# Clearing of the layer-1 expert dispatch buffers in DRAM before the token scatter

A Trainium2 kernel in raw Bass, reviewed for correctness before it was run.

## The reference

~~~python
import numpy as np
import jax
import jax.numpy as jnp
def _softmax(x, axis=-1):
    return jax.nn.softmax(x, axis=axis)
def _gelu(x):
    return jax.nn.gelu(x, approximate=True)
def _silu(x):
    return jax.nn.silu(x)
def _sigmoid(x):
    return jax.nn.sigmoid(x)
def _layernorm(x, axis=-1, eps=1e-05):
    m = jnp.mean(x, axis=axis, keepdims=True)
    v = jnp.var(x, axis=axis, keepdims=True)
    return (x - m) / jnp.sqrt(v + eps)
def _scatter_add(tgt, idx, src, axis=0):
    return tgt.at[idx].add(src)
def _segment_sum(src, seg, n):
    return jax.ops.segment_sum(src, seg, n)
kernel_name = 'mk_xattn_ffn_d2_seqx_r4_4ac187'
def setup_inputs(seed: int=0):
    np.random.seed(seed)
    _w = jnp.asarray
    def _rec_inputs():
        import jax
        import jax.numpy as jnp
        _rk = jax.random.key(seed)
        x = -0.0001033 + 0.9999 * jax.random.normal(jax.random.fold_in(_rk, 1), (4, 1024, 256), jnp.float32)
        _lenS = 1024 - jax.random.randint(jax.random.fold_in(_rk, 7), (4,), 0, max(1, 1024 // 4) + 1, jnp.int32)
        _lenS2 = 64 - jax.random.randint(jax.random.fold_in(_rk, 8), (4,), 0, max(1, 64 // 4) + 1, jnp.int32)
        _ctx_1024P = jax.random.normal(jax.random.fold_in(_rk, 11), (4, 16, 256), jnp.float32)
        _ctx_1024c = jax.random.dirichlet(jax.random.fold_in(_rk, 511), 0.3 * jnp.ones((16,), jnp.float32), (4, 64))
        _ctx_1024t = jnp.einsum('bsk,bkd->bsd', _ctx_1024c, _ctx_1024P)
        _ctx_1024t = _ctx_1024t * jax.lax.rsqrt(jnp.mean(jnp.square(_ctx_1024t)) + 1e-12) * 0.953939
        ctx_1024 = -0.000292821 + 1.00034 * (_ctx_1024t + 0.3 * jax.random.normal(jax.random.fold_in(_rk, 611), (4, 64, 256), jnp.float32))
        return (x, ctx_1024)
    x, ctx_1024 = _rec_inputs()
    def _L0_xattn_setup():
        import jax, jax.numpy as jnp
        import numpy as np
        from jax import lax
        B, T, F = (32, 128, 256)
        CONV_UNITS = 512
        SHORT_UNITS = 512
        RATE = 4
        key = jax.random.key(seed)
        k1, k2, k3 = jax.random.split(key, 3)
        inputs = jax.random.normal(k1, (B, T, F), dtype=jnp.float32)
        memory = jax.random.normal(k2, (B, CONV_UNITS + SHORT_UNITS, F), dtype=jnp.float32)
        conv_w = jax.random.normal(k3, (RATE, F, F), dtype=jnp.float32) * 0.02
        conv_b = jnp.zeros((F,), dtype=jnp.float32)
        return {'inputs': inputs, 'memory': memory, 'conv_w': conv_w, 'conv_b': conv_b, 'conv_units': CONV_UNITS, 'short_units': SHORT_UNITS, 'rate': RATE}
    _L0_xattn_all = _L0_xattn_setup()
    _L0_xattn_in = {k: v for k, v in _L0_xattn_all.items() if k in ('conv_w', 'conv_b')}
    del _L0_xattn_all
    def _L0_ffn_setup():
        import jax, jax.numpy as jnp
        import numpy as np
        E = 8
        K = 2
        key = jax.random.key(seed)
        ks = jax.random.split(key, 8)
        B, T, d = (4, 512, 256)
        h = 4 * d // E
        s = 0.02
        X = jax.random.normal(ks[0], (B, T, d), jnp.float32)
        routing_W = jax.random.normal(ks[1], (E, d), jnp.float32) * s
        expert_bias = jnp.zeros((E,), jnp.float32)
        sW1 = jax.random.normal(ks[2], (d, h), jnp.float32) * s
        sb1 = jnp.zeros((h,), jnp.float32)
        sW2 = jax.random.normal(ks[3], (h, d), jnp.float32) * s
        sb2 = jnp.zeros((d,), jnp.float32)
        rW1 = jax.random.normal(ks[4], (E, d, h), jnp.float32) * s
        rb1 = jnp.zeros((E, h), jnp.float32)
        rW2 = jax.random.normal(ks[5], (E, h, d), jnp.float32) * s
        rb2 = jnp.zeros((E, d), jnp.float32)
        return dict(X=X, routing_W=routing_W, expert_bias=expert_bias, sW1=sW1, sb1=sb1, sW2=sW2, sb2=sb2, rW1=rW1, rb1=rb1, rW2=rW2, rb2=rb2)
    _L0_ffn_all = _L0_ffn_setup()
    _L0_ffn_in = {k: v for k, v in _L0_ffn_all.items() if k in ('routing_W', 'expert_bias', 'sW1', 'sb1', 'sW2', 'sb2', 'rW1', 'rb1', 'rW2', 'rb2')}
    del _L0_ffn_all
    def _L1_xattn_setup():
        import jax, jax.numpy as jnp
        import numpy as np
        NUM_HEADS = 16
        KEY_SIZE = 64
        VALUE_SIZE = 64
        MODEL_SIZE = 256
        B, S, D = (2, 512, 256)
        def _vs_init(key, shape):
            fan_in = shape[0]
            stddev = np.sqrt(1.0 / fan_in) / 0.8796256610342398
            return stddev * jax.random.truncated_normal(key, -2.0, 2.0, shape, dtype=jnp.float32)
        key = jax.random.key(seed)
        ks = jax.random.split(key, 7)
        query = jax.random.normal(ks[0], (B, S, D), dtype=jnp.float32)
        k_in = jax.random.normal(ks[1], (B, S, D), dtype=jnp.float32)
        v_in = jax.random.normal(ks[2], (B, S, D), dtype=jnp.float32)
        Wq = _vs_init(ks[3], (D, NUM_HEADS * KEY_SIZE))
        Wk = _vs_init(ks[4], (D, NUM_HEADS * KEY_SIZE))
        Wv = _vs_init(ks[5], (D, NUM_HEADS * VALUE_SIZE))
        Wo = _vs_init(ks[6], (NUM_HEADS * VALUE_SIZE, MODEL_SIZE))
        bq = jnp.zeros((NUM_HEADS * KEY_SIZE,), jnp.float32)
        bk = jnp.zeros((NUM_HEADS * KEY_SIZE,), jnp.float32)
        bv = jnp.zeros((NUM_HEADS * VALUE_SIZE,), jnp.float32)
        bo = jnp.zeros((MODEL_SIZE,), jnp.float32)
        return {'query': query, 'key': k_in, 'value': v_in, 'Wq': Wq, 'bq': bq, 'Wk': Wk, 'bk': bk, 'Wv': Wv, 'bv': bv, 'Wo': Wo, 'bo': bo}
    _L1_xattn_all = _L1_xattn_setup()
    _L1_xattn_in = {k: v for k, v in _L1_xattn_all.items() if k in ('Wq', 'bq', 'Wk', 'bk', 'Wv', 'bv', 'Wo', 'bo')}
    del _L1_xattn_all
    def _L1_ffn_setup():
        import jax, jax.numpy as jnp
        import numpy as np
        DIM = 256
        NUM_EXPERTS = 8
        TOP_K = 2
        HIDDEN = int(DIM * 1.5)
        key = jax.random.key(seed)
        k_x, k_r, k_w1, k_w2, k_w3 = jax.random.split(key, 5)
        B, T = (2, 1024)
        s_in = 1.0 / np.sqrt(DIM)
        s_h = 1.0 / np.sqrt(HIDDEN)
        return {'x': jax.random.normal(k_x, (B, T, DIM), dtype=jnp.float32), 'Wr': jax.random.uniform(k_r, (DIM, NUM_EXPERTS), minval=-s_in, maxval=s_in, dtype=jnp.float32), 'W1': jax.random.uniform(k_w1, (NUM_EXPERTS, DIM, HIDDEN), minval=-s_in, maxval=s_in, dtype=jnp.float32), 'W2': jax.random.uniform(k_w2, (NUM_EXPERTS, HIDDEN, DIM), minval=-s_h, maxval=s_h, dtype=jnp.float32), 'W3': jax.random.uniform(k_w3, (NUM_EXPERTS, DIM, HIDDEN), minval=-s_in, maxval=s_in, dtype=jnp.float32)}
    _L1_ffn_all = _L1_ffn_setup()
    _L1_ffn_in = {k: v for k, v in _L1_ffn_all.items() if k in ('Wr', 'W1', 'W2', 'W3')}
    del _L1_ffn_all
    return {'x': x, 'ctx_1024': ctx_1024, 'L0_xattn_conv_w': _L0_xattn_in['conv_w'], 'L0_xattn_conv_b': _L0_xattn_in['conv_b'], 'L0_ffn_routing_W': _L0_ffn_in['routing_W'], 'L0_ffn_expert_bias': _L0_ffn_in['expert_bias'], 'L0_ffn_sW1': _L0_ffn_in['sW1'], 'L0_ffn_sb1': _L0_ffn_in['sb1'], 'L0_ffn_sW2': _L0_ffn_in['sW2'], 'L0_ffn_sb2': _L0_ffn_in['sb2'], 'L0_ffn_rW1': _L0_ffn_in['rW1'], 'L0_ffn_rb1': _L0_ffn_in['rb1'], 'L0_ffn_rW2': _L0_ffn_in['rW2'], 'L0_ffn_rb2': _L0_ffn_in['rb2'], 'L1_xattn_Wq': _L1_xattn_in['Wq'], 'L1_xattn_bq': _L1_xattn_in['bq'], 'L1_xattn_Wk': _L1_xattn_in['Wk'], 'L1_xattn_bk': _L1_xattn_in['bk'], 'L1_xattn_Wv': _L1_xattn_in['Wv'], 'L1_xattn_bv': _L1_xattn_in['bv'], 'L1_xattn_Wo': _L1_xattn_in['Wo'], 'L1_xattn_bo': _L1_xattn_in['bo'], 'L1_ffn_Wr': _L1_ffn_in['Wr'], 'L1_ffn_W1': _L1_ffn_in['W1'], 'L1_ffn_W2': _L1_ffn_in['W2'], 'L1_ffn_W3': _L1_ffn_in['W3']}
def reference(x, ctx_1024, L0_xattn_conv_w, L0_xattn_conv_b, L0_ffn_routing_W, L0_ffn_expert_bias, L0_ffn_sW1, L0_ffn_sb1, L0_ffn_sW2, L0_ffn_sb2, L0_ffn_rW1, L0_ffn_rb1, L0_ffn_rW2, L0_ffn_rb2, L1_xattn_Wq, L1_xattn_bq, L1_xattn_Wk, L1_xattn_bk, L1_xattn_Wv, L1_xattn_bv, L1_xattn_Wo, L1_xattn_bo, L1_ffn_Wr, L1_ffn_W1, L1_ffn_W2, L1_ffn_W3):
    import jax
    import jax.numpy as jnp
    def _L0_xattn_ref(inputs, memory, conv_w, conv_b, conv_units, short_units, rate):
        import jax, jax.numpy as jnp
        import numpy as np
        from jax import lax
        B, T, F = (32, 128, 256)
        CONV_UNITS = 512
        SHORT_UNITS = 512
        RATE = 4
        b, t, f = inputs.shape
        conv_mem = memory[:, :conv_units]
        short_mem = memory[:, -short_units:]
        old_memory = short_mem[:, :t]
        compression = lax.conv_general_dilated(old_memory, conv_w, window_strides=(rate,), padding='VALID', dimension_numbers=('NWC', 'WIO', 'NWC')) + conv_b
        tc = compression.shape[1]
        new_short = jnp.concatenate([short_mem[:, t:], inputs], axis=1)
        new_conv = jnp.concatenate([conv_mem[:, tc:], compression], axis=1)
        return jnp.concatenate([new_conv, new_short], axis=1)
    def _L0_ffn_ref(X, routing_W, expert_bias, sW1, sb1, sW2, sb2, rW1, rb1, rW2, rb2):
        import jax, jax.numpy as jnp
        import numpy as np
        E = 8
        K = 2
        B, T, d = X.shape
        shared = jax.nn.silu(X @ sW1 + sb1) @ sW2 + sb2
        logits = jnp.einsum('btd,ed->bte', X, routing_W) + expert_bias
        activation = jnp.sqrt(jax.nn.softplus(logits))
        top_vals, top_idx = jax.lax.top_k(activation, K)
        combine = jnp.sum(jax.nn.one_hot(top_idx, E, dtype=X.dtype) * top_vals[..., None], axis=-2)
        Xf = X.reshape(-1, d)
        cf = combine.reshape(-1, E)
        hdn = jax.nn.silu(jnp.einsum('nd,edh->enh', Xf, rW1) + rb1[:, None, :])
        y = jnp.einsum('enh,ehd->end', hdn, rW2) + rb2[:, None, :]
        routed = jnp.einsum('ne,end->nd', cf, y).reshape(B, T, d)
        return shared + routed
    def _L1_xattn_ref(query, key, value, Wq, bq, Wk, bk, Wv, bv, Wo, bo):
        import jax, jax.numpy as jnp
        import numpy as np
        NUM_HEADS = 16
        KEY_SIZE = 64
        VALUE_SIZE = 64
        MODEL_SIZE = 256
        B, S, D = (2, 512, 256)
        def _vs_init(key, shape):
            fan_in = shape[0]
            stddev = np.sqrt(1.0 / fan_in) / 0.8796256610342398
            return stddev * jax.random.truncated_normal(key, -2.0, 2.0, shape, dtype=jnp.float32)
        b, s, _ = query.shape
        q = (query @ Wq + bq).reshape(b, s, NUM_HEADS, KEY_SIZE)
        k = (key @ Wk + bk).reshape(b, key.shape[1], NUM_HEADS, KEY_SIZE)
        v = (value @ Wv + bv).reshape(b, value.shape[1], NUM_HEADS, VALUE_SIZE)
        logits = jnp.einsum('bshd,bShd->bhsS', q, k) / np.sqrt(KEY_SIZE).astype(np.float32)
        weights = jax.nn.softmax(logits, axis=-1)
        attn = jnp.einsum('bhsS,bShd->bshd', weights, v).reshape(b, s, NUM_HEADS * VALUE_SIZE)
        return attn @ Wo + bo
    def _L1_ffn_ref(x, Wr, W1, W2, W3):
        import jax, jax.numpy as jnp
        import numpy as np
        DIM = 256
        NUM_EXPERTS = 8
        TOP_K = 2
        HIDDEN = int(DIM * 1.5)
        B, T, C = x.shape
        xf = x.reshape(-1, C)
        gate_logits = xf @ Wr
        w, idx = jax.lax.top_k(gate_logits, TOP_K)
        w = jax.nn.softmax(w, axis=-1)
        comb = jnp.sum(w[:, :, None] * jax.nn.one_hot(idx, NUM_EXPERTS, dtype=w.dtype), axis=1)
        h = jnp.einsum('nc,ech->neh', xf, W1)
        g = jnp.einsum('nc,ech->neh', xf, W3)
        y = jnp.einsum('neh,ehc->nec', jax.nn.silu(h) * g, W2)
        out = jnp.einsum('nec,ne->nc', y, comb)
        return out.reshape(B, T, C)
    x = x + _L0_xattn_ref(ctx_1024, _layernorm(x, axis=-1), L0_xattn_conv_w, L0_xattn_conv_b, 512, 512, 4)
    x = x + _L0_ffn_ref(_layernorm(x, axis=-1), L0_ffn_routing_W, L0_ffn_expert_bias, L0_ffn_sW1, L0_ffn_sb1, L0_ffn_sW2, L0_ffn_sb2, L0_ffn_rW1, L0_ffn_rb1, L0_ffn_rW2, L0_ffn_rb2)
    x = x + _L1_xattn_ref(_layernorm(x, axis=-1), ctx_1024, ctx_1024, L1_xattn_Wq, L1_xattn_bq, L1_xattn_Wk, L1_xattn_bk, L1_xattn_Wv, L1_xattn_bv, L1_xattn_Wo, L1_xattn_bo)
    x = x + _L1_ffn_ref(_layernorm(x, axis=-1), L1_ffn_Wr, L1_ffn_W1, L1_ffn_W2, L1_ffn_W3)
    return x
_drawn_inputs = setup_inputs
def setup_inputs(seed=0):
    import zlib
    import numpy as np
    out = dict(_drawn_inputs(seed))
    spreads = {'L0_xattn_conv_b': (0.0, 0.8),
     'L0_ffn_expert_bias': (0.0, 0.1),
     'L0_ffn_sb1': (0.0, 0.8),
     'L0_ffn_sb2': (0.0, 0.1),
     'L0_ffn_rb1': (0.0, 0.685),
     'L0_ffn_rb2': (0.0, 0.1),
     'L1_xattn_bq': (0.0, 0.462),
     'L1_xattn_bk': (0.0, 0.8),
     'L1_xattn_bv': (0.0, 0.1),
     'L1_xattn_bo': (0.0, 0.1)}
    factors = {}
    for name, (base, spread) in spreads.items():
        noise = np.random.default_rng([zlib.crc32(name.encode()), seed]).standard_normal(out[name].shape)
        drawn = base * np.exp(spread * noise) if base else spread * noise
        out[name] = jnp.asarray(drawn.astype(out[name].dtype))
    for name, factor in factors.items():
        out[name] = (out[name] * factor).astype(out[name].dtype)
    return out
~~~

## The kernel before

This version passed the check below.

Parts that the change does not touch are left out, as marked.

~~~python
from contextlib import ExitStack
import numpy as np
import concourse.bass as bass
from concourse import mybir
F32 = mybir.dt.float32
F32R = mybir.dt.float32r
BF16 = mybir.dt.bfloat16
I32 = mybir.dt.int32
ALU = mybir.AluOpType
ACT = mybir.ActivationFunctionType
AX = mybir.AxisListType
P = 128
NB, T, D = 4, 1024, 256
DC = D // P
S = 64
TILES = NB * T // P
BT = T // P
BATCHES = ((0, 1, 2), (3,))
GROUPS = len(BATCHES)
G0 = [g[0] * BT for g in BATCHES]
GT = [len(g) * BT for g in BATCHES]
GM = max(GT)
E = 8
E9 = E + 1
H0, H1 = 128, 384
QT = 4
QN = QT * P
QUADS = TILES // QT
UNITS = QUADS * E9
HC1 = H1 // P
XW = 260
SLOTS = [2 * n + E for n in GT]
SLOT0 = [sum(SLOTS[:g]) for g in range(GROUPS)]
SM = max(SLOTS)
SA = sum(SLOTS)
NHEAD, DH = 16, 64
PAIRS = NHEAD // 2
HK = NHEAD * S
CONV = 512
RATE = 4
DEEP = 3
EPS = 1e-5
SMALL = 5
REST = 6
MAGIC = 1597463007.0
def build(nc, x, ctx_in, conv_w, conv_b, rout_w, rout_b, sw1, sb1, sw2, sb2, rw1, rb1, rw2, rb2,
          wq, bq, wk, bk, wv, bv, wo, bo, wr, w1, w2, w3, out):
    st = ExitStack()
    with st:
        st.enter_context(nc.allow_non_contiguous_dma(reason="bias columns and router weights, small"))
        def sb(name, shape, dt=F32, stack=st):
            return stack.enter_context(nc.sbuf_tensor(name, shape, dt))
        def sem(name):
            return st.enter_context(nc.semaphore(name))
        X = sb("X", [P, TILES, D])
        crow = sb("crow", [65, 2 * D + P])
        zero4 = sb("zero4", [P, XW])
        def carve(mem, at, n, pattern=None, **k):
            v = mem[:, at:at + n]
# ... lines 60 to 74 left out
        L = sb("L", [P, TILES, E])
        oh1, oh2, wk1, wk2 = (sb(n, [P, TILES, E]) for n in ("oh1", "oh2", "wk1", "wk2"))
        m1, m2, hot = (sb(n, [P, TILES]) for n in ("m1", "m2", "hot"))
        M = sb("M", [P, E * GM], BF16)
        segm = sb("segm", [P, GROUPS, E * GM])
        thr = sb("thr", [P, GM])
        slotno = sb("slotno", [P, SM])
# ... lines 82 to 96 left out
        C = sb("C", [S, D], stack=s1)[:, :]
# ... lines 98 to 107 left out
        CT = sb("CT", [P, 2, D], stack=s1)[:, :, :]
        U = sb("U", [P, 2, D], stack=s1)[:, :, :]
        UT = sb("UT", [P, DC, NB * S], stack=s1)[:, :, :]
# ... lines 111 to 121 left out
        sel = sb("sel", [2 * E9, E9, P], F32R, s2)
        cf = sb("cf", [P, TILES, 2 * E9], F32R, s2)
        cfq = [sb(f"cfq{k}", [2 * E9, QN], F32R, s2) for k in range(2)]
        xh, xl = (sb(n, [P, QUADS, DC, QN], F32R, s2) for n in ("xh", "xl"))
        hsl = [sb(f"hsl{k}", [P, QN], stack=s2) for k in range(2)]
        hg = [sb(f"hg{k}", [P, QN], stack=s2) for k in range(2)]
        hh = [sb(f"hh{k}", [P, QN], F32R, s2) for k in range(2)]
        hl = [sb(f"hl{k}", [P, QN], F32R, s2) for k in range(2)]
        s2.close()
        N = [None, sb("N1", [P, GT[1], XW])]
        B = sb("B", [P, 4096])
        s3 = ExitStack()
        Ah, Al, Vh, Vl = [], [], [], []
        for k in range(2):
            for lst, n, shape in ((Ah, "Ah", [P, DC, HK]), (Al, "Al", [P, DC, HK]), (Vh, "Vh", [P, PAIRS, D]), (Vl, "Vl", [P, PAIRS, D])):
                lst.append(sb(f"{n}{k}", shape, F32R, s3))
        vraw = B[:, 0:2048].rearrange("p (m n) -> p m n", m=4)
        def pieces(v, k):
            v = v[k][:, :, :]
            return v.rearrange("p c (m n) -> p (c m) n", n=512) if v.shape[1] == DC else v.rearrange("p (m c) n -> p m (c n)", c=2)
        cb = [sb(f"cb{k}", [2, HK], F32R, s3) for k in range(2)]
        pr = [sb(f"pr{k}", [P, HK], stack=s3)[:, :] for k in range(2)]
        prh, prl = (sb(n, [P, HK], F32R, s3) for n in ("prh", "prl"))
        xn_a = [sb(f"xna{k}", [P, D], stack=s3)[:, :] for k in range(2)]
        xah, xal = ([sb(f"{n}{k}", [P, DC, P], F32R, s3) for k in range(2)] for n in ("xah", "xal"))
        N[0] = sb("N0g", [P, GT[0], XW], stack=s3)
        s3.close()
        w13l = sb("w13l", [P, DC, E, 2 * H1], F32R)
        w2_sb = sb("w2_sb", [P, HC1, E, D])
        w13h = sb("w13h", [P, DC, E, 2 * H1], F32R)
        xs = [carve(B, XW * k, XW) for k in range(4)]
        xTh, xTl = ([sb(f"{n}{k}", [P, DC, P], F32R) for k in range(2)] for n in ("xTh", "xTl"))
        hs = [carve(B, 1552 + H1 * k, H1) for k in range(2)]
        hT = [carve(B, 2320 + H1 * k, H1, "p (c n) -> p c n", c=HC1) for k in range(2)]
        ys = [carve(B, 3088 + 256 * k, 256) for k in range(2)]
        wcol = carve(B, 3600, 4)
        xnT4 = [carve(B, 1024 * k, 1024, "p (c n) -> p c n", c=DC) for k in range(2)]
        tot = carve(B, 0, E * GM)
        inc = carve(B, 256, E * GM)
        cmp = carve(B, 2048, SM * E)
        lgT = [B[0:E, 2560 + 512 * k:3072 + 512 * k] for k in range(2)]
        psum = st.enter_context(nc.psum_tensor("psum", [P, 8, 512], F32))
        bank = [psum[:, k, :] for k in range(8)]
        XS = [nc.dram_tensor(f"xs_dram{g}", [SLOTS[g] * P, XW], F32).ap() for g in range(GROUPS)]
        YS = [nc.dram_tensor(f"ys_dram{g}", [SLOTS[g] * P, D], F32).ap() for g in range(GROUPS)]
        AD = nc.dram_tensor("a_dram", [NB, P, DC, HK], F32).ap()
        VD = nc.dram_tensor("vw_dram", [NB, P, PAIRS, D], F32).ap()
        WD = nc.dram_tensor("w13_dram", [DC, P, E, 2 * H1], F32).ap()
        CD = nc.dram_tensor("c_dram", [NB, 2, HK], F32).ap()
        names = """consts ctx_in u_in x_in0 x_in1 x_in2 x_in3 s_in0 s_in1 s_in2 s_in3 qk_in wd_in w_in0 w_in1 w_in2 w_in3 w_hi w_lop w_lod vo_in small_in rest_in cw_in l0_in l1_in zeroed
            u_norm ut_p ut_sb c_p c_sb s_norm c_put0 c_put1 c_put2 c_put3 x_sum
            pre_t pre_ts wqt_p wqt_sb k_p k_sb v_p v_sb a_p vw_p st_sb st_out00 st_out01 st_out02 st_out10 st_out11 st_out12 st_out20 st_out21 st_out22 st_out30 st_out31 st_out32
            c2_p c2_c c2_t c2_h c2_l c2_out
            l_ro l_sel l_w l_b2h l_b2 l_xn l_tp l_xh l_xl l_lg l_lt l_lgt l_cf l_cft l_cfa l_cfd
            l_cfq l_bc l_h l_hs l_hg l_hh l_hl l_y l_xu
            n_r t_p xt_a xt_d ro_p ro_sb ro_t
            spa spd r_m r_pt rout sc1 sc2
            xs_in0 xs_in1 xs_in2 xs_in3 e_tp e_xt e_xl e_h e_g e_hs e_hg e_htp e_ht e_y e_ys e_st0 e_st1
            a_in v_in av_ld cb_in0 cb_in1 av_h av_l a_xn a_tp a_xh a_xl a_lg a_sub a_ex a_sm a_pn a_ptp a_ph a_pl a_o a_xu
            gat10 gat11 gat20 gat21 stored bar_pe bar_act bar_dve bar_sp""".split()
        s = {n: sem(n) for n in names}
        class Marks:
            def __init__(self, eng, own):
                self.eng, self.own, self.n = eng, own, 0
            def meet(self):
                self.n += 1
                self.eng.drain()
                self.eng.sem_inc(s[self.own], 1)
                for other in ("bar_pe", "bar_act", "bar_dve", "bar_sp"):
                    if other != self.own:
                        self.eng.wait_ge(s[other], self.n)
        block = st.enter_context(nc.Block())
        @block.sync
        def _(sp):
            meet = Marks(sp, "bar_sp").meet
            sp.dma_start(CT, ctx_in.rearrange("(q b) s d -> (b s) q d", q=2)).then_inc(s["ctx_in"], 16)
            sp.dma_start(wv_sb, wv.rearrange("(c p) n -> p c n", p=P)).then_inc(s["vo_in"], 16)
            sp.dma_start(wo_sb, wo.rearrange("(j p) n -> p j n", p=P)).then_inc(s["vo_in"], 16)
            for b in range(NB):
                sp.dma_start(U[S * (b % 2):S * (b % 2) + S, b // 2, :],
                             x[b, CONV:CONV + S, :]).then_inc(s["u_in"], 16)
            for c in range(DC):
                sp.dma_start(convw_sb[:, :, c, :], conv_w[:, c * P:c * P + P, :].rearrange("k p n -> p k n")).then_inc(s["cw_in"], 16)
            for b in range(NB):
                t0 = b * BT
                k = S // RATE
                sp.dma_start(N0[:, t0:t0 + 4, :],
                             x[b, k:k + CONV, :].rearrange("(t p) d -> p t d", p=P)).then_inc(s[f"s_in{b}"], 16)
                sp.dma_start(N0[:, t0 + 4:t0 + 7, :],
                             x[b, CONV + S:T - S, :].rearrange("(t p) d -> p t d", p=P)).then_inc(s[f"s_in{b}"], 16)
                sp.dma_start(N0[0:S, t0 + 7, :], x[b, T - S:T, :]).then_inc(s[f"s_in{b}"], 16)
                sp.dma_start(N0[S:P, t0 + 7, :], ctx_in[b]).then_inc(s[f"s_in{b}"], 16)
                sp.dma_start(X[:, t0:t0 + BT, :], x[b].rearrange("(t p) d -> p t d", p=P)).then_inc(s[f"x_in{b}"], 16)
            for j in range(PAIRS):
                for i in range(4):
                    sp.wait_ge(s["st_sb"], 4 * j + i + 1)
                    if i < DC:
                        sp.dma_start(AD[:, :, i, P * j:P * j + P].rearrange("b p n -> p b n"),
                                     st_r[i][j % DEEP].rearrange("p (b n) -> p b n", b=NB)).then_inc(s[f"st_out{i}{j % DEEP}"], 16)
                    else:
                        h = i - DC
                        sp.dma_start(VD[2 * h:2 * h + 2, :, j, :].rearrange("b p n -> p b n"),
                                     st_r[i][j % DEEP].rearrange("p (b n) -> p b n", b=2)).then_inc(s[f"st_out{i}{j % DEEP}"], 16)
            for part, (src, done) in enumerate(((c_h, "c2_h"), (c_l, "c2_l"))):
                sp.wait_ge(s[done], 1)
                for b in range(NB):
                    sp.dma_start(CD[b, part, :].rearrange("(j n) -> j n", n=P), src.bitcast(F32)[b::NB, :]).then_inc(s["c2_out"], 16)
            sp.wait_ge(s["c2_out"], 16 * 2 * NB)
            for i in range(4):
                for d in range(DEEP):
                    sp.wait_ge(s[f"st_out{i}{d}"], 16 * len(range(d, PAIRS, DEEP)))
            meet()
            for c in range(DC):
                sp.dma_start(w1_raw[:, c, 0:E, :], rw1[:, c * P:c * P + P, :].rearrange("e p h -> p e h")).then_inc(s["l0_in"], 16)
                sp.dma_start(w1_raw[:, c, E, :], sw1[c * P:c * P + P, :]).then_inc(s["l0_in"], 16)
            sp.dma_start(w2_raw[:, 0:E, :], rw2.rearrange("e p n -> p e n")).then_inc(s["l0_in"], 16)
            sp.dma_start(w2_raw[:, E, :], sw2).then_inc(s["l0_in"], 16)
            for k in (0, E9):
                sp.dma_start(b2_raw[k:k + E, :], rb2).then_inc(s["l0_in"], 16)
                sp.dma_start(b2_raw[k + E:k + E9, :], sb2.rearrange("(a n) -> a n", a=1)).then_inc(s["l0_in"], 16)
            for g in range(GROUPS):
                sp.dma_start(XS[g].rearrange("(p r) d -> p r d", p=P),
                             zero4[:, :].rearrange("p (a d) -> p a d", a=1).to_broadcast([P, SLOTS[g], XW])).then_inc(s["zeroed"], 16)
            for c in range(DC):
                for half, w in enumerate((w1, w3)):
                    sp.dma_start(WD[c, :, :, half * H1:half * H1 + H1],
                                 w[:, c * P:c * P + P, :].rearrange("e p h -> p e h")).then_inc(s["wd_in"], 16)
            sp.wait_ge(s["l_tp"], QUADS)
            sp.dma_start(araw[:, :, :], AD[0].rearrange("p c (m n) -> p (c m) n", n=512)).then_inc(s["a_in"], 16)
            meet()
            def store_rows(g):
                half = GT[g] // 2
                for part in range(2):
                    sp.wait_ge(s[f"gat2{part}"], 8 * (G0[g] + GT[g]))
                    t0, t1 = G0[g] + half * part, G0[g] + half * part + half
                    for b in BATCHES[g]:
                        a, z = max(t0, b * BT), min(t1, b * BT + BT)
                        if a < z:
                            o = out[b, (a - b * BT) * P:(z - b * BT) * P, :].rearrange("(t p) d -> p t d", p=P)
                            sp.dma_start(o, X[:, a:z, :]).then_inc(s["stored"], 16)
            def experts():
                def load(j, b, g, early=False):
                    if not early:
                        sp.wait_ge(s["e_xt"], j - 3)
                    sp.dma_start(xs[b], XS[g][bass.ds((j + (-SLOT0[g])) * P, P), :]).then_inc(s[f"xs_in{b}"], 16)
                def store(j, b, g):
                    sp.wait_ge(s["e_ys"], j + 1)
                    sp.dma_start(YS[g][bass.ds((j + (-SLOT0[g])) * P, P), :], ys[b]).then_inc(s[f"e_st{b}"], 16)
                def steps(h0, h1, g):
                    with sp.Fori(h0, h1) as h_:
                        i = h_ * 4
                        for r in range(4):
                            load(i + (r + 6), (r + 2) % 4, g)
                            store(i + r, r % 2, g)
                def step(j):
                    if j + 6 < SA:
                        load(j + 6, (j + 6) % 4, int(j + 6 >= SLOTS[0]))
                    store(j, j % 2, int(j >= SLOTS[0]))
                sp.wait_ge(s["sc1"], 16 * GT[0])
                sp.wait_ge(s["sc2"], 16 * GT[0])
                for j in range(6):
                    load(j, j % 4, 0, j < 4)
                first, last = (SLOTS[0] - 6) // 4, (SA - 6) // 4
                steps(0, first, 0)
                sp.wait_ge(s["sc1"], 16 * TILES)
                sp.wait_ge(s["sc2"], 16 * TILES)
                for j in range(4 * first, SLOTS[0]):
                    step(j)
                steps(SLOTS[0] // 4, last, 1)
                store_rows(0)
                for j in range(4 * last, SA):
                    step(j)
            for g in range(GROUPS):
                for b in range(NB) if g == 0 else ():
                    k = b % 2
                    if b:
                        if b == 1:
                            sp.wait_ge(s["av_ld"], 2)
                        sp.wait_ge(s["av_l"], 8 * b - 2)
                        sp.dma_start(araw[:, :, :], AD[b].rearrange("p c (m n) -> p (c m) n", n=512)).then_inc(s["a_in"], 16)
                    sp.dma_start(vraw, VD[b].rearrange("p (m c) n -> p m (c n)", c=2)).then_inc(s["v_in"], 16)
                    if b >= 2:
                        sp.wait_ge(s["a_lg"], BT * (b - 1))
                    sp.dma_start(cb[k][:, :].bitcast(F32), CD[b]).then_inc(s[f"cb_in{k}"], 16)
                if g == GROUPS - 1:
                    sp.wait_ge(s["wd_in"], 32 * DC)
                    sp.wait_ge(s["a_o"], TILES - BT)
                    for i in range(4):
                        if i == 2:
                            sp.wait_ge(s["a_xu"], TILES)
                        c, e = i // 2, E // 2 * (i % 2)
                        sp.dma_start(w13l[:, c, e:e + E // 2, :].bitcast(F32), WD[c, :, e:e + E // 2, :]).then_inc(s[f"w_in{i}"], 16)
                    sp.wait_ge(s["sc2"], 16 * GT[0])
                    for c in range(HC1):
                        sp.dma_start(w2_sb[:, c, :, :], w2[:, c * P:c * P + P, :].rearrange("e p n -> p e n")).then_inc(s["l1_in"], 16)
            meet()
            experts()
            store_rows(1)
            sp.wait_ge(s["stored"], 16 * (NB + 2))
        @block.gpsimd
        def _(po):
            po.memset(ident[:, :], 0.0)
            po.memset(upper[:, :], 0.0)
            po.memset(ones_b[:, :], 1.0)
            po.memset(ones8[:, :], 1.0)
            po.memset(ones[:, :], 1.0)
            po.memset(segm[:, :, :], 1.0)
            po.memset(ones2[:, :].bitcast(F32), 1.0)
            po.memset(warm[:, :], 0.0)
            po.iota(prio[:, :], pattern=[[-1, E]], base=E, channel_multiplier=0,
                    allow_small_or_imprecise_dtypes=True)
            po.iota(thr[:, :], pattern=[[P, GM]], base=0, channel_multiplier=0,
                    allow_small_or_imprecise_dtypes=True)
            po.iota(slotno[:, :], pattern=[[1, SM]], base=0, channel_multiplier=0,
                    allow_small_or_imprecise_dtypes=True)
            po.memset(zero4[:, :], 0.0)
            po.drain()
            for g in range(GROUPS):
                po.memset(segm[:, g, 0:E * GT[g]].rearrange("p (e t) -> p e t", e=E)[:, :, 0:1], 0.0)
            po.affine_select(out=ident[:, :], in_=ident[:, :], compare_op=ALU.not_equal, fill=1.0,
                             base=0, pattern=[[-1, P]], channel_multiplier=1)
            po.affine_select(out=upper[:, :], in_=upper[:, :], compare_op=ALU.is_ge, fill=1.0,
                             base=0, pattern=[[-1, P]], channel_multiplier=1)
            po.drain()
            po.memset(segones, 0.0)
            po.drain()
            for k in range(2):
                po.memset(kbd[k], 0.0)
                po.memset(vbd[k], 0.0)
            po.drain()
            po.memset(segones[:, 0:S], 1.0)
            po.drain()
            po.sem_inc(s["consts"], 2)
            po.wait_ge(s["c_sb"], 1)
            k = S // RATE
            def put(b):
                po.wait_ge(s["s_norm"], b + 1)
                po.dma_start(N0[P - k:P, b * BT + 3, :], C[k * b:k * b + k, :]).then_inc(s[f"c_put{b}"], 16)
            put(0)
            for b in range(NB - 1):
                put(b + 1)
                po.wait_ge(s[f"c_put{b}"], 16)
                po.wait_ge(s[f"x_in{b}"], 16)
                for t in range(b * BT, b * BT + BT, 2):
                    last = po.tensor_tensor(X[:, t:t + 2, :], X[:, t:t + 2, :], N0[:, t:t + 2, :], ALU.add)
                last.then_inc(s["x_sum"], 1)
            po.wait_ge(s["c2_h"], 1)
            po.tensor_tensor(c_l, c_r, c_h.bitcast(F32), ALU.subtract).then_inc(s["c2_l"], 1)
            def after(n):
                for other in ("bar_pe", "bar_act", "bar_dve", "bar_sp"):
                    po.wait_ge(s[other], n)
            after(1)
            po.wait_ge(s["l0_in"], 16 * 10)
            for raw, high, low in ((w1_raw, w1h[:, :, :, :], w1l[:, :, :, :]), (w2_raw, w2h[:, :, :], w2l[:, :, :])):
                po.tensor_copy(high, raw)
                po.drain()
                last = po.tensor_tensor(low, raw, high.bitcast(F32), ALU.subtract)
                last.then_inc(s["l_w"], 1)
            after(2)
            for g in range(GROUPS):
                po.memset(N[g][:, :, D:XW], 0.0)
            po.drain()
            po.sem_inc(s["consts"], 1)
            def split_low(k, m, v):
                raw, high, low = ((araw, Ah, Al), (vraw, Vh, Vl))[v]
                po.tensor_tensor(pieces(low, k)[:, m, :], raw[:, m, :], pieces(high, k)[:, m, :].bitcast(F32),
                                 ALU.subtract).then_inc(s["av_l"], 1)
            def scale(n):
                v = pr[n % 2].rearrange("p (h n) -> p h n", n=S)
                po.wait_ge(s["a_sm"], n + 1)
                po.tensor_tensor(v, v, sm[n % 2][:, :].rearrange("p (a b) -> p a b", b=1).to_broadcast([P, NHEAD, S]),
                                 ALU.mult).then_inc(s["a_pn"], 1)
            def scatter(g, k, t0, t1):
                for t in range(G0[g] + t0, G0[g] + t1):
                    po.indirect_dma_start(
                        XS[g], bass.IndirectOffsetOnAxis(ap=slot[k][:, t:t + 1], axis=0),
                        N[g][:, t - G0[g], :], None).then_inc(s[f"sc{k + 1}"], 16)
            def second(g):
                t0, n = G0[g], GT[g]
                po.wait_ge(s["sc1"], 16 * (t0 + n))
                po.tensor_copy(N[g][:, :, D:D + 1], wt[1][:, t0:t0 + n].rearrange("p (t a) -> p t a", a=1))
                po.drain()
            def gather(g):
                for b in range(2):
                    po.wait_ge(s[f"e_st{b}"], 8 * (SLOT0[g] + SLOTS[g]))
                half = GT[g] // 2
                for k in range(2):
                    for part in range(2):
                        t0 = G0[g] + half * part
                        if k:
                            po.wait_ge(s[f"gat1{part}"], 8 * (G0[g] + GT[g]))
                        for t in range(t0, t0 + half):
                            po.indirect_dma_start(
                                X[:, t, :], None, YS[g],
                                bass.IndirectOffsetOnAxis(ap=slot[k][:, t:t + 1], axis=0),
                                compute_op=ALU.add).then_inc(s[f"gat{k + 1}{part}"], 16)
                for part in range(2):
                    po.wait_ge(s[f"gat2{part}"], 8 * (G0[g] + GT[g]))
            for v in range(2):
                for m in range(4):
                    if v or m < 2:
                        po.wait_ge(s["av_h"], 4 * v + m + 1)
                        split_low(0, m, v)
            for b in BATCHES[0]:
                for r in range(BT):
                    scale(b * BT + r)
                    if 2 <= r < 6:
                        for v in range(2):
                            po.wait_ge(s["av_h"], 8 * (b + 1) + 2 * (r - 2) + v + 1)
                            split_low(1 - b % 2, r - 2, v)
            po.wait_ge(s["zeroed"], 16 * GROUPS)
            po.wait_ge(s["rout"], 1)
            half, step = BT // 2, 5
            ahead = GT[0] - half * step
            scatter(0, 0, 0, ahead)
            for r in range(BT):
                scale(G0[1] + r)
                if r < half:
                    scatter(0, 0, ahead + step * r, ahead + step * r + step)
                else:
                    if r == half:
                        second(0)
                    scatter(0, 1, step * (r - half), step * (r - half) + step)
            scatter(0, 1, step * (BT - half), GT[0])
            for i in range(3):
                po.wait_ge(s["w_hi"], i + 1)
                low, high = (v[:, i // 2, E // 2 * (i % 2):E // 2 * (i % 2) + E // 2, :] for v in (w13l, w13h))
                po.tensor_tensor(low, low.bitcast(F32), high.bitcast(F32), ALU.subtract).then_inc(s["w_lop"], 1)
            po.wait_ge(s["sc2"], 16 * GT[0])
            po.wait_ge(s["rout"], 2)
            scatter(1, 0, 0, GT[1])
            second(1)
            scatter(1, 1, 0, GT[1])
            po.wait_ge(s["sc2"], 16 * TILES)
            gather(0)
            gather(1)
        @block.tensor
        def _(pe):
            meet = Marks(pe, "bar_pe").meet
            def mm(o, l, r, start, stop):
                return nc.tensor.matmul(o, l, r, start=start, stop=stop)
            pe.wait_ge(s["consts"], 2)
            pe.wait_ge(s["ctx_in"], 16)
            for q in range(2):
                for c in range(DC):
                    last = nc.tensor.transpose(bank[0][:, 256 * c + P * q:256 * c + P * q + P],
                                               CT[:, q, c * P:c * P + P], ident[:, :])
            last.then_inc(s["pre_t"], 1)
            pe.wait_ge(s["qk_in"], 32)
            for m in range(4):
                if m >= 2:
                    pe.wait_ge(s["wqt_sb"], m - 1)
                for h in range(2):
                    for c in range(DC):
                        last = nc.tensor.transpose(bank[1 + m % 2][:, 256 * h + P * c:256 * h + P * c + P],
                                                   wq_sb[:, c, (2 * m + h) * P:(2 * m + h + 1) * P], ident[:, :])
                last.then_inc(s["wqt_p"], 1)
            pe.wait_ge(s["pre_ts"], 1)
            pe.wait_ge(s["wqt_sb"], 4)
            pe.wait_ge(s["small_in"], 16 * SMALL)
            pe.wait_ge(s["vo_in"], 32)
            def keys_values(j):
                if j >= 1:
                    pe.wait_ge(s["k_sb"], j)
                for c in range(DC):
                    last = mm(bank[0][:, 0:256], wk_sb[:, c, j * P:j * P + P], ctxT[:, c, :], c == 0, c == DC - 1)
                last.then_inc(s["k_p"], 1)
                if j >= 1:
                    pe.wait_ge(s["v_sb"], j)
                for c in range(DC):
                    last = mm(bank[1][:, 0:256], wv_sb[:, c, j * P:j * P + P], ctxT[:, c, :], c == 0, c == DC - 1)
                last.then_inc(s["v_p"], 1)
            keys_values(0)
            for j in range(PAIRS):
                if j + 1 < PAIRS:
                    keys_values(j + 1)
                pe.wait_ge(s["k_sb"], j + 1)
                for c in range(DC):
                    if j >= 1:
                        pe.wait_ge(s["st_sb"], 4 * (j - 1) + c + 1)
                    mm(bank[2 + c], wqT[:, j, c * P:c * P + P], kbd[j % 2], True, True).then_inc(s["a_p"], 1)
                for b in range(NB):
                    last = mm(bank[7][:, NB * j + b:NB * j + b + 1], kbd[j % 2][:, b * P:b * P + P], bcols[:, 0, j:j + 1], True, True)
                last.then_inc(s["c2_p"], 1)
                pe.wait_ge(s["v_sb"], j + 1)
                for h in range(2):
                    if j >= 1:
                        pe.wait_ge(s["st_sb"], 4 * (j - 1) + DC + h + 1)
                    for b in (2 * h, 2 * h + 1):
                        o = bank[5 + h][:, 256 * (b % 2):256 * (b % 2) + 256]
                        last = mm(o, vbd[j % 2][:, b * P:b * P + P], wo_sb[:, j, :], True, j > 0)
                        if j == 0:
                            last = mm(o, segones, rows[:, D:2 * D], False, True)
                    last.then_inc(s["vw_p"], 1)
                if j == 1:
                    pe.wait_ge(s["u_norm"], 1)
                    for q in range(2):
                        for c in range(DC):
                            last = nc.tensor.transpose(bank[4][:, 256 * c + P * q:256 * c + P * q + P],
                                                       U[:, q, c * P:c * P + P], ident[:, :])
                    last.then_inc(s["ut_p"], 1)
                    pe.wait_ge(s["ut_sb"], 1)
                    pe.wait_ge(s["cw_in"], 16 * DC)
                    for k in range(RATE):
                        for c in range(DC):
                            mm(bank[4][0:S, 0:D], UT[:, c, k::RATE], convw_sb[:, k, c, :], k == 0 and c == 0, False)
                    mm(bank[4][0:S, 0:D], ones[64:65, 0:S], rows[:, 0:D], False, True).then_inc(s["c_p"], 1)
            pe.wait_ge(s["c2_c"], 1)
            pe.wait_ge(s["c_sb"], 1)
            nc.tensor.transpose(bank[4][0:PAIRS * NB, 0:P], c_col, ident[:, :]).then_inc(s["c2_t"], 1)
            meet()
            def layer0():
                def rows_t(q):
                    pe.wait_ge(s["l_xn"], q + 1)
                    if q >= 2:
                        pe.wait_ge(s["l_xl"], q - 1)
                    for c in range(DC):
                        for t in range(QT):
                            last = nc.tensor.transpose(bank[2 * (q % 2) + c][:, t * P:t * P + P],
                                                       xnq[q % 2][:, t, c * P:c * P + P], ident[:, :])
                    last.then_inc(s["l_tp"], 1)
                def logits(q):
                    if q == 0:
                        pe.wait_ge(s["l_ro"], 1)
                    pe.wait_ge(s["l_xl"], q + 1)
                    if q >= 2:
                        pe.wait_ge(s["l_lt"], q - 1)
                    for i, (w, a) in enumerate(((roh, xh), (roh, xl), (rol, xh))):
                        for c in range(DC):
                            last = nc.tensor.matmul(bank[6 + q % 2][0:E, :], w[:, c, :], a[:, q, c, :],
                                                    start=i == c == 0, stop=i == 2 and c == DC - 1)
# ... lines 553 to 819 left out
        def _(ac):
# ... lines 821 to 832 left out
            rest += [(roT[1][:, :, :], wr.rearrange("(c p) e -> p c e", p=P)),
                     (rb_bc[:, :], rout_b.rearrange("(a e) -> a e", a=1).to_broadcast([P, E]))]
            rest += [(roT[0][:, c, :], rout_w[:, c * P:c * P + P].rearrange("e p -> p e")) for c in range(DC)]
            assert len(rest) == REST
# ... lines 837 to 935 left out
            def router(g):
                def high(i):
                    c, e = i // 2, E // 2 * (i % 2)
                    ac.wait_ge(s[f"w_in{i}"], 16)
                    act(w13h[:, c, e:e + E // 2, :], w13l[:, c, e:e + E // 2, :].bitcast(F32), ACT.Copy).then_inc(s["w_hi"], 1)
                if g == GROUPS - 1:
                    ac.wait_ge(s["a_xu"], TILES)
                    high(0)
# ... lines 944 to 956 left out
                if g == 0:
                    attention(1, rest=False)
                if g == GROUPS - 1:
                    ac.wait_ge(s["sc1"], 16 * GT[0])
                    ac.wait_ge(s["sc2"], 16 * GT[0])
# ... lines 962 to 965 left out
                act(w, w, ACT.Exp).then_inc(s["spd"], 1)
                if g == GROUPS - 1:
                    high(3)
                    table(3, ACT.Silu)
# ... lines 970 to 1086 left out
        def _(ve):
            meet = Marks(ve, "bar_dve").meet
            tt, ts, stt = nc.vector.tensor_tensor, nc.vector.tensor_scalar, nc.vector.scalar_tensor_tensor
            def bc(v, n):
                return v.rearrange("p (a b) -> p a b", b=1).to_broadcast([P, v.shape[1], n])
            def rep(v, n):
                return v.rearrange("p (b a) -> p b a", b=1).to_broadcast([P, n, v.shape[1]])
            def rsqrt(o, v, tmp):
                ts(o.bitcast(I32), v.bitcast(I32), 1, None, ALU.logical_shift_right)
# ... lines 1096 to 1180 left out
            def layer0():
# ... lines 1182 to 1199 left out
                def plane(o):
                    return ident[0:k2, o:o + E9].rearrange("p (e a) -> p e a", a=1).to_broadcast([k2, E9, P])
                tt(sel[:, :, :], plane(0), plane(E9), ALU.add).then_inc(s["l_sel"], 1)
                ve.wait_ge(s["l_b2h"], 1)
# ... lines 1204 to 1269 left out
            def router(g):
# ... lines 1271 to 1315 left out
                last_t = inc_.rearrange(e3, e=E)[:, :, n - 1:n]
                tt(ta_.rearrange(e3, e=E), last_t.to_broadcast([P, E, n]), rep(thr[:, 0:n], E), ALU.is_gt)
                tt(tb_, inc_, tot_, ALU.subtract)
                ve.drain()
# ... lines 1320 to 1324 left out
                tt(te[:, :], ti[:, :], te[:, :], ALU.subtract)
                cm = cmp[:, 0:SLOTS[g] * E].rearrange("p (j e) -> p j e", e=E)
                tt(cm, bc(slotno[:, 0:SLOTS[g]], E), rep(ti[:, :], SLOTS[g]), ALU.is_ge)
                ve.drain()
                tb3 = tb_.rearrange(e3, e=E)
                stt(tb3, bc(te[:, :], n), float(P), tb3, ALU.mult, ALU.add)
                nc.vector.tensor_reduce(eid_f[:, 0:SLOTS[g]], cm, AX.X, ALU.add)
                ve.drain()
                ts(eid[:, SLOT0[g]:SLOT0[g] + SLOTS[g]], eid_f[:, 0:SLOTS[g]], float(E - 1), None, ALU.min)
                for k, oh in enumerate((oh1, oh2)):
                    tt(wk1[:, 0:n, :], oh[:, 0:n, :], tb3.rearrange("p e t -> p t e"), ALU.mult)
# ... lines 1336 to 1340 left out
                ve.sem_inc(s["rout"], 1)
                if g == GROUPS - 1:
                    ve.wait_ge(s["w_hi"], 4)
                    low, high = (v[:, 1, E // 2:E, :] for v in (w13l, w13h))
# ... lines 1345 to 1477 left out
_INS = ['x', 'ctx_1024', 'L0_xattn_conv_w', 'L0_xattn_conv_b', 'L0_ffn_routing_W', 'L0_ffn_expert_bias', 'L0_ffn_sW1',
# ... lines 1479 to 1481 left out
def kernel(**inputs):
# ... lines 1483 to 1488 left out
    for name in _INS:
        a = _np.ascontiguousarray(inputs[name])
        arrays[f"in_{name}_dram"] = a
        args.append(nc.dram_tensor(f"in_{name}_dram", a.shape, _mybir.dt.from_np(a.dtype), kind="ExternalInput").ap())
    args.append(nc.dram_tensor("out_0_dram", (NB, T, D), _mybir.dt.float32, kind="ExternalOutput").ap())
# ... lines 1494 to 1497 left out
~~~

## The change

The layer-1 expert stage scatters routed token rows into `XS[g]`, runs every 128-row slot tile through its expert, and gathers rows back by token. The earlier version first filled `XS` with zeros from `zero4`, about 10.6 MB of DRAM writes, and held the first scatter until they landed. Each real row is written by the scatter before it is read, and padding rows are never gathered, so this version drops the fill and its wait. That frees DMA time during layer 0 and lets the scatter depend on the router alone.

~~~diff
--- before.py
+++ after.py
@@ -238,11 +238,8 @@
             sp.dma_start(w2_raw[:, E, :], sw2).then_inc(s["l0_in"], 16)
             for k in (0, E9):
                 sp.dma_start(b2_raw[k:k + E, :], rb2).then_inc(s["l0_in"], 16)
                 sp.dma_start(b2_raw[k + E:k + E9, :], sb2.rearrange("(a n) -> a n", a=1)).then_inc(s["l0_in"], 16)
-            for g in range(GROUPS):
-                sp.dma_start(XS[g].rearrange("(p r) d -> p r d", p=P),
-                             zero4[:, :].rearrange("p (a d) -> p a d", a=1).to_broadcast([P, SLOTS[g], XW])).then_inc(s["zeroed"], 16)
             for c in range(DC):
                 for half, w in enumerate((w1, w3)):
                     sp.dma_start(WD[c, :, :, half * H1:half * H1 + H1],
                                  w[:, c * P:c * P + P, :].rearrange("e p h -> p e h")).then_inc(s["wd_in"], 16)
@@ -428,9 +425,8 @@
                     if 2 <= r < 6:
                         for v in range(2):
                             po.wait_ge(s["av_h"], 8 * (b + 1) + 2 * (r - 2) + v + 1)
                             split_low(1 - b % 2, r - 2, v)
-            po.wait_ge(s["zeroed"], 16 * GROUPS)
             po.wait_ge(s["rout"], 1)
             half, step = BT // 2, 5
             ahead = GT[0] - half * step
             scatter(0, 0, 0, ahead)
~~~

## The check

The check is the build for the chip, then a run in the instruction-level simulator with its race detector on. The run must end, and the outputs must be finite and agree with the reference within bounds. The ways it can end:

A. it passes
B. a data race: two accesses to the same memory (SBUF, PSUM or DRAM) that nothing orders, a PSUM bank conflict among them
C. a semaphore race: a wait that different increments can meet, or an increment or clear that is not ordered with a wait and can change what the wait sees
D. deadlock or hang: instructions wait on each other for ever, whether the build finds the cycle, the simulator stops, or the run times out
E. NaN or inf turns up in an output or on the way
F. wrong values: finite, but they differ from the reference by more than the check allows
G. a read of memory that was never written or still holds another tile's data, or an access out of bounds
H. the build refuses the kernel: no space, an operand or instruction that the hardware rules do not allow, or a check of the builder such as low-precision accumulation
I. the chip stops the program with an error

## The review, before the run

**Contents of `XS` (highest risk).** The only writers left are the indirect DMAs in `scatter`, which write `N[g][:, t - G0[g], :]` to the rows named by `slot[k]`.
- Group 0 has GT = 24, so `SLOTS = 2 * n + E` gives 56 tiles, or 7168 rows. Two scatters of 24 × 128 rows cover 6144 rows.
- Group 1 has GT = 8, so 24 tiles, or 3072 rows, of which 2048 are covered.
- In each group 1024 rows have no writer, whatever the routing. They sit at each expert's padded tail and in unused tiles at the end.

**Readers of `XS`.** `load` copies the full 128 × 260 block into `xs[b]`: `XS[g][bass.ds((j + (-SLOT0[g])) * P, P), :]`. The loop walks all SA = 80 tiles, with no skip by expert count. Every unwritten row is therefore loaded, weight column `D` included. The simulator fills unwritten memory with NaN, so these rows carry NaN into `xs`, then into the transpose, the high/low split, both matmuls, the activation and `ys`. Group 0 meets this at the first expert whose count is not a multiple of 128, or in the spare tiles at the latest.

**Can the NaN stay harmless?** `gather` reads `YS` only at `slot[k]`, so padding rows of `YS` never reach `X`. In the expert matmuls a token is one output row, so a NaN token would spoil only its own row. The PE transposes are less certain. If transpose is evaluated as a product with `ident`, NaN × 0 is NaN, and one padding row spoils its whole 128-row tile, real tokens included. If it is a pure move, the final output stays finite, but engine instructions still produce NaN on the way. The author's own `po.memset(N[g][:, :, D:XW], 0.0)` defines even the spare columns before scattering, so the earlier design left nothing undefined in these rows. The removed fill did the same for the padding rows.

**Ordering after the removal.** The fill was the only other writer of `XS`, so its write-after-write ordering against the scatter is no longer needed. The first scatter still follows `po.wait_ge(s["rout"], 1)`, which covers the slots. Loads follow `sc1` and `sc2` at 16·24 for group 0 and 16·32 for group 1. No race appears.

**Semaphore counts.** `zeroed` loses both its increments (2 × 16) and its only shown wait. The name stays declared and unused, which is harmless. `scatter(0, 0, ...)` issues 4 + 4·5 = 24, and `scatter(0, 1, ...)` issues 4·5 + 4 = 24. Group 1 adds 8 to each. These match the waits. `wd_in` still gets 4 × 16 = 64 against `32 * DC` = 64. No deadlock is created.

**Hidden ordering through `zeroed`.** That wait guarded only the fill DMAs. `l0_in`, `wd_in` and `a_in` keep their own waits.

**Other buffers.** `zero4` is still memset and merely loses a reader. SBUF layout, PSUM banks, shapes and dtypes are unchanged. The build has nothing new to refuse.

**`YS`.** `store` writes all 80 tiles, so no gathered row is unwritten.

**Numerics on real rows.** These are unchanged unless a transpose spreads the NaN.

The place of least trust is `load` in `experts()`. It reads whole tiles whose padding rows no longer have a writer, and no mask or finite fill follows in the shown code. The route to a pass needs both a pure-move transpose and a simulator that tolerates NaN in intermediate results. A refusal at the uninitialised read itself is possible, but a NaN fill makes a non-finite value the likelier first symptom.

Chances: A 16%, B 2%, C 1%, D 1%, E 63%, F 3%, G 13%, H 1%, I 0%.

Forecast: E

## The result

The version produced NaN or inf.

~~~text
NonfiniteError: xs_dram0 has 1820 nan elements, 5.46875%
~~~

## Why

**The fault.** The change deletes the only instructions that gave a value to the padding rows of `XS`: the two `sp.dma_start(XS[g].rearrange("(p r) d -> p r d", p=P), ...)` fills from `zero4`. It also deletes their wait, `po.wait_ge(s["zeroed"], 16 * GROUPS)`. The remaining writers in the printed code are the scatters, and they write only the rows named by `slot[k]`.

**Why some rows have no writer.** The router gives each expert whole tiles. `thr` holds multiples of 128, the count is compared with it by `ALU.is_gt`, and each expert's start is scaled by `float(P)` in `stt(tb3, bc(te[:, :], n), float(P), tb3, ALU.mult, ALU.add)`. An expert whose count is not a multiple of 128 therefore leaves the tail of its last tile empty. In group 0, `SLOTS = [2 * n + E for n in GT]` gives 2 · 24 + 8 = 56 tiles, or 7168 rows. The two scatters place 2 · 24 · 128 = 6144 rows, so 1024 have no writer.

**The reader.** `load` takes all 128 rows of a tile: `sp.dma_start(xs[b], XS[g][bass.ds((j + (-SLOT0[g])) * P, P), :])`. Nothing limits it to the filled rows. The simulator fills unwritten memory with NaN.

**The message.** 1820 is 5.46875% of 33280, and 33280 is 128 · 260, exactly one `load` block of `XS`. 1820 / 260 = 7 and 7 / 128 = 5.46875%. This fits a tile with 121 scattered rows and 7 untouched rows over the full width `XW`. The name `xs_dram0` points to group 0's DRAM buffer, so the evidence points to the check firing on the load's source, before any expert arithmetic on that tile. An entirely unused tile would have shown 100%.

**Not a late scatter.** Before the first load the sync engine waits `sp.wait_ge(s["sc1"], 16 * GT[0])` and the same on `sc2`. Each is 16 · 24, met only when all 24 scatters of that choice have landed. The missing rows are missing for good.

**Repair.** No repaired version is shown. The smallest one the evidence supports is to restore both hunks, which gives back the version that passed. The fill supplies finite rows. The wait keeps it ahead of the first scatter. Restoring the fill alone is not run.

Within this kernel the restored fill is a real cure for the undefined read. The padding rows become zero, and `gather` reads `YS` only at the rows in `slot[k]`, so their results are not used. Filling only the padding rows might cost less traffic, but it is not run. Clearing the tails of `xs` after the load would not cure it, because the load itself would still read rows that were never written.

The other sites are not involved. The `wd_in` loads that follow the removed loop, the scatter counts, and the now idle `zeroed` and `zero4` do not cause the message.

**Not settled.** The message names neither the instruction nor the tile, so which expert has the 7 empty rows is unknown. No run shows whether the final output would have been wrong if execution had continued, and the printed code does not settle it, because the expert stage on the tensor engine is among the lines left out.

## On a chip

On a chip the padding rows would hold whatever bytes the DRAM buffer had before, which may or may not be finite; this rests on the code, which no longer writes them. `gather` skips these rows, so harm would need a non-finite padding row to reach real rows of its tile, for example in a transpose, which the Trainium skill's TensorE page describes as a matmul with the identity as one operand. Nothing shown settles whether that spreads NaN, so harm on a chip is possible but not demonstrated.

## The review in hindsight

The forecast was right. The deciding step was counting writers against readers: 7168 rows against 6144 scattered, with `load` copying whole tiles "with no skip by expert count". It also placed the first failure in group 0, "at the first expert whose count is not a multiple of 128, or in the spare tiles at the latest", and a partly filled tile of `xs_dram0` fits that.

One weakness is that it weighed whether the PE transposes spread NaN and looked for the NaN mainly in engine results on the way. The message names the DRAM buffer itself, so the DMA's source is the likely first failure and the transpose question was not needed. The review did mention a refusal at the read as possible, and rightly took a non-finite value for the likelier first symptom.

## What to carry to other kernels

When a change removes a clear or fill, list every byte range later instructions read from that buffer and find the remaining writer of each. A scatter into padded, tile-aligned slots covers only the routed rows, while a whole-tile load reads the padding too. That a later gather ignores the padding does not make the load defined: here the run stopped with a count that fits 7 unwritten rows of a 128-row block. Dividing the reported count by the row width, and the percentage into the count, can suggest the shape of the access that failed; here both matched one `load` block.
